# A change to a kernel

A Trainium2 kernel in raw Bass. Each change is traced through the code before it is run; then its result is given, and at the end why.

## The inputs

The reference program's inputs, by name, type and shape:

~~~text
x: float32 [8, 512, 256]
ctx_1024: float32 [8, 512, 256]
mask_Bx1xS2_bf1: bool [8, 1, 512]
L0_xattn_Wk: float32 [256, 256]
L0_xattn_bk: float32 [256]
L0_xattn_Wv: float32 [256, 256]
L0_xattn_bv: float32 [256]
L0_xattn_Wq: float32 [256, 256]
L0_xattn_bq: float32 [256]
L0_xattn_Wo: float32 [256, 256]
L0_xattn_bo: float32 [256]
L0_ffn_ln1_g: float32 [256]
L0_ffn_ln1_b: float32 [256]
L0_ffn_ln2_g: float32 [256]
L0_ffn_ln2_b: float32 [256]
L0_ffn_w_qkv: float32 [256, 768]
L0_ffn_w_o: float32 [256, 256]
L0_ffn_w_gate: float32 [256, 8]
L0_ffn_w1: float32 [8, 256, 1024]
L0_ffn_b1: float32 [8, 1024]
L0_ffn_w2: float32 [8, 1024, 256]
L0_ffn_b2: float32 [8, 256]
L1_xattn_Wq: float32 [256, 256]
L1_xattn_bq: float32 [256]
L1_xattn_Wk: float32 [256, 256]
L1_xattn_bk: float32 [256]
L1_xattn_Wv: float32 [256, 256]
L1_xattn_bv: float32 [256]
L1_ffn_w_gate: int32 [768, 256]
L1_ffn_w_up: int32 [768, 256]
L1_ffn_w_down: int32 [256, 768]
~~~

## The kernel

This version passes the check below. Parts that the changes do not touch are left out, as marked.

~~~python
import numpy as np
import concourse.bass as bass
from concourse import mybir
from contextlib import ExitStack
F32 = mybir.dt.float32
BF16 = mybir.dt.bfloat16
I32 = mybir.dt.int32
U8 = mybir.dt.uint8
U32 = mybir.dt.uint32
F16 = mybir.dt.float16
ALU = mybir.AluOpType
ACT = mybir.ActivationFunctionType
AX = mybir.AxisListType
ds = bass.ds
P = 128
B, S, D = 8, 512, 256
TT = S // P
DC = D // P
H, HD = 16, 16
HP = 32
GH = 4
NG = H // GH
G_ALL = B * NG
EPS = 1e-5
NEG = -1e30
E_N, FF = 8, 1024
FC = FF // P
NT = B * TT
TE = 256
CHOSEN = 2
XSCALE = 16.0
TILES = CHOSEN * B * S // TE + E_N - 1
WSCALE = 64.0
# ... lines 34 to 37 left out
    def __init__(self, eng, sem):
        self.eng, self.sem, self.n = eng, sem, 0
# ... lines 40 to 46 left out
class Ctx:
    def __init__(self, nc, tag, stack):
        self.nc, self.tag, self.stack, self.sems = nc, tag, stack, []
    def sb(self, name, shape, dt=F32):
        return self.stack.enter_context(self.nc.sbuf_tensor(f"{self.tag}_{name}", shape, dt))
    def ps(self, name, shape, dt=F32):
        return self.stack.enter_context(self.nc.psum_tensor(f"{self.tag}_{name}", shape, dt))
    def sem(self, name):
        self.sems.append(self.stack.enter_context(self.nc.semaphore(f"{self.tag}_{name}")))
        return self.sems[-1]
# ... lines 57 to 59 left out
MC = 60000.0
NSC = 1024.0
PRODUCTS = ((0, 0), (0, 1), (1, 0))
LOW, HIGH = 1, 0
def v_at(b, t, h):
    return ((b * TT + t) * H + h) * HC
def v_view(vall):
    return vall[:, 0:B * TT * VROW].rearrange("p (b t h c) -> p b (t h) c", b=B, t=TT, h=H)
def identity(pool, tile, set_done, count):
    pool.memset(tile[:], 0.0).then_inc(set_done, 1)
    pool.wait_ge(set_done, count)
    pool.affine_select(out=tile[:], in_=tile[:], compare_op=ALU.not_equal, fill=1.0, base=0,
                       pattern=[[-1, P]], channel_multiplier=1).then_inc(set_done, 1)
# ... lines 73 to 88 left out
def transposes(pe, psT, src, ident):
    for t in range(TT):
        for d in range(DC):
# ... lines 92 to 98 stand in the diff
    yT = c.sb("yT", [P, 2, DC, S], F16)
    pk = [c.sb(f"pk{p}", [P, 2, 2, DC, S], F16) for p in range(2)]
    wf, w16 = c.sb("wf", [P, DC, 3, D]), c.sb("w16", [P, 2, DC, 3, D], F16)
    bk, bq, bv = c.sb("bk", [P, DC]), c.sb("bq", [P, DC]), c.sb("bv", [P, 2, D])
# ... lines 103 to 109 stand in the diff
    const_in, w_in, m_in, m_out = c.sem("const_in"), c.sem("w_in"), c.sem("m_in"), c.sem("m_out")
    x_in, c_in, qk_out = ([c.sem(f"{n}{p}") for p in range(2)] for n in ("x_in", "c_in", "qk_out"))
    (set_done, m_ready, wh_ready, wl_ready, bias_ready, ch_ready, ctx_ready, x_read, var_ready, va_ready, rstd_ready,
     y_ready, t_ps, yh_ready, yT_ready, k_ps, kh_ready, kl_ready, q_ps, qh_ready, ql_ready, v_ps, v_free) = (
        c.sem(n) for n in ("set_done", "m_ready", "wh_ready", "wl_ready", "bias_ready", "ch_ready", "ctx_ready",
# ... lines 115 to 120 stand in the diff
            def load(n):
                if n >= 2:
                    sp.wait_ge(y_ready, n - 1)
                sp.dma_start(xin[n % 2][:], scr["x_src"][n].rearrange("(t p) d -> p t d", p=P)
                             ).then_inc(x_in[n % 2], 16)
                if n >= 2:
                    sp.wait_ge(ctx_ready, n - 1)
                sp.dma_start(cin[n % 2][:], scr["c_src"][n].rearrange("(c p) s -> p c s", p=P)
                             ).then_inc(c_in[n % 2], 16)
# ... lines 130 to 132 left out
            for tile, src in ((bk[:], w["bk"]), (bq[:], w["bq"]), (bv[:, 0, :], w["bv"]), (bv[:, 1, :], w["bv"])):
                sp.dma_start(tile, src).then_inc(const_in, 16)
            sp.dma_start(m8[:], w["mask"]).then_inc(m_in, 16)
            load(1)
            sp.wait_ge(m_ready, 1)
            sp.dma_start(scr["mask"], row[:]).then_inc(m_out, 16)
            for n in range(B):
                if n + 2 < B:
                    load(n + 2)
                for k, ready in ((KK, kl_ready), (QQ, ql_ready)):
# ... lines 143 to 159 stand in the diff
                if n >= 2:
                    pool.wait_ge(t_ps, n - 1)
# ... lines 162 to 227 left out
        def _(act):
            def context_high(n):
# ... lines 230 to 232 left out
                act.copy(ctx[n % 2][:, HIGH], cin[n % 2][:]).then_inc(ch_ready, 1)
            act.wait_ge(w_in, 48)
            for d in range(DC):
                act.mul(w16[:, HIGH, d], wf[:, d], WS16).then_inc(wh_ready, 1)
            context_high(0)
            act.wait_ge(bias_ready, 2)
            for n in range(B):
                par = n % 2
                if n >= 2:
                    act.wait_ge(qk_out[par], 32 * (n // 2))
# ... lines 243 to 249 left out
                act.mul(yT[:, HIGH].rearrange("p c s -> p (c s)"), psT[:], YS4).then_inc(yh_ready, 1)
                if n + 1 < B:
                    context_high(n + 1)
                for u in range(DC):
                    act.wait_ge(q_ps, n * DC + u + 1)
                    act.activation(pk[par][:, QQ, HIGH, u, :], psQ[u][:], ACT.Identity, bias=bq[:, u:u + 1]
                                   ).then_inc(qh_ready, 1)
# ... lines 257 to 263 stand in the diff
                for u in range(DC):
                    if n > 0:
                        pe.wait_ge(kl_ready, (n - 1) * DC + u + 1)
                    wide(pe, psK[u][:], w16, KK, u, ctx[par]).then_inc(k_ps, 1)
# ... lines 268 to 270 left out
                transposes(pe, psT, y[par], ident[:]).then_inc(t_ps, 1)
# ... lines 272 to 277 left out
                for u in range(DC):
# ... lines 279 to 285 stand in the diff
    pk = [c.sb(f"pk{p}", [P, 2, 2, DC, S], F16) for p in range(2)]
# ... lines 287 to 289 left out
    bk, bq, bv = c.sb("bk", [P, DC]), c.sb("bq", [P, DC]), c.sb("bv", [P, 2, D])
# ... lines 291 to 297 stand in the diff
    x_in, x_out, qk_out = ([c.sem(f"{n}{p}") for p in range(2)] for n in ("x_in", "x_out", "qk_out"))
    (set_done, g_ready, wh_ready, wl_ready, bias_ps, bias_ready, xb_ready, o_ready, xo_ready, x_read, var_ready,
     va_ready, rstd_ready, y_ready, y1_ready, t_ps, t_free, yh_ready, yT_ready, k_ps, kh_ready, kl_ready, q_ps,
     qh_ready, ql_ready, v_ps, v_free) = (
        c.sem(n) for n in ("set_done", "g_ready", "wh_ready", "wl_ready", "bias_ps", "bias_ready", "xb_ready",
# ... lines 303 to 310 left out
    with nc.Block() as block:
        @block.sync
        def _(sp):
            def load(n):
                if n >= 2:
                    sp.wait_ge(xo_ready, 2 * (n - 1))
                sp.dma_start(xin[n % 2][:], scr["x_src"][n].rearrange("(t p) d -> p t d", p=P)
                             ).then_inc(x_in[n % 2], 16)
# ... lines 319 to 326 left out
            for n in range(B):
# ... lines 328 to 330 left out
                for tile, dst in ((xo, scr["x_dst"]), (y1, scr["y_dst"])):
                    sp.dma_start(dst[n].rearrange("(t p) d -> p t d", p=P), tile[n % 2][:]).then_inc(x_out[n % 2], 16)
                for k, ready in ((KK, kl_ready), (QQ, ql_ready)):
# ... lines 334 to 347 stand in the diff
                pool.wait_ge(x_in[n % 2], 16 * (n // 2 + 1))
                pool.tensor_tensor(xin[n % 2][:], xin[n % 2][:], bo[:].unsqueeze(1).to_broadcast([P, TT, D]), ALU.add
# ... lines 350 to 352 left out
            for n in range(B):
# ... lines 354 to 360 left out
                for k, tile, ready in ((1, y, y_ready), (0, y1, y1_ready)):
# ... lines 362 to 365 left out
                                                  rstd[:, k, t:t + 1], ALU.subtract, ALU.mult)
# ... lines 367 to 372 stand in the diff
                par = n % 2
# ... lines 374 to 437 left out
        def _(act):
# ... lines 439 to 450 left out
            for n in range(B):
# ... lines 452 to 458 left out
                if n >= 2:
                    act.wait_ge(qk_out[par], 32 * (n // 2))
# ... lines 461 to 466 left out
        def _(pe):
            def turn(m):
                if m == 1:
                    pe.wait_ge(o_ready, 1)
                elif m >= 2:
                    pe.wait_ge(yT_ready, m - 1)
                transposes(pe, psT, oall[:, m], ident[:]).then_inc(t_ps, 1)
            def out_proj(m):
# ... lines 475 to 479 left out
                for v in range(2):
                    for t in (2 * v, 2 * v + 1):
                        for d in range(DC):
# ... lines 483 to 489 stand in the diff
                for u in range(DC):
# ... lines 491 to 501 left out
            for n in range(B):
# ... lines 503 to 505 left out
                transposes(pe, psT, y[n % 2], ident[:]).then_inc(t_ps, 1)
# ... lines 507 to 515 left out
                if n + 2 < B:
                    turn(n + 2)
                for k, psX, made, low in ((KK, psK, k_ps, kl_ready), (QQ, psQ, q_ps, ql_ready)):
                    for u in range(DC):
# ... lines 520 to 557 stand in the diff
        c.sem(n) for n in ("s_ps", "s_free", "e_ps", "p_ready", "pv_done", "part_done", "nparts_ready", "nT_ps",
                           "nrow_ready", "oT_ready", "o_ps", "rc_ready", "on_ready"))
    ZROWS = TILES * TE // G_ALL
    ZR = 3
    assert ZROWS * G_ALL == TILES * TE and ZROWS % ZR == 0
# ... lines 563 to 646 stand in the diff
                if G + 1 < G_ALL:
                    shift_rows(G + 1)
# ... lines 649 to 733 stand in the diff
                    shifted(G, j)
                    if G + LA < G_ALL:
                        score(G + LA, j)
                    if j == 1 and G > 0:
# ... lines 738 to 753 stand in the diff
                act.wait_ge(pv_done, TT * (G + 1))
                if G >= 2:
                    act.wait_ge(o_ps, G - 1)
                act.copy(oT[G % 2][:], psO[:]).then_inc(oT_ready, 1)
# ... lines 758 to 837 stand in the diff
    xres = c.sb("xres", [P, TT, D])
# ... lines 839 to 841 left out
    ident = c.sb("ident", [P, P])
# ... lines 843 to 855 left out
    const_in, set_done = c.sem("const_in"), c.sem("set_done")
    x_in, xfs_out, gate_out, ob_out = ([c.sem(f"{n}{p}") for p in range(2)] for n in (
        "x_in", "xfs_out", "gate_out", "ob_out"))
    (stats_done, agg_done, u_ps, o_ready, x_used, v_ps, v_free, var_ready, rstd_ready, y_ready, hi_ready, xfs_ready, tr_ps, yT_ready, logit_ready,
     exp_ready, gates_ready, gT_ps, gT_ready, ob_ready, pe_done, own, l_ps, l_free) = (
        c.sem(n) for n in ("stats_done", "agg_done", "u_ps", "o_ready", "x_used", "v_ps", "v_free", "var_ready", "rstd_ready", "y_ready", "hi_ready",
# ... lines 862 to 874 left out
    with nc.Block() as block:
        @block.sync
        def _(sp):
            def load(n, par):
                if not is_(n, 0, 1):
                    sp.wait_ge(x_used, n - 1)
                for tile, src in ((yin, scr["y1"]), (xin, scr["x1"])):
                    sp.dma_start(tile[par][:], src[ds(n, 1)].rearrange("o (t p) d -> p (o t) d", p=P)
                                 ).then_inc(x_in[par], 16)
# ... lines 884 to 1043 left out
            def turn(m):
                if m >= 1:
                    pe.wait_ge(o_ready, m)
                transposes(pe, psU, oall[:, m], ident[:]).then_inc(u_ps, 1)
# ... lines 1048 to 1102 left out
    first = c.sb("first", [P, NT, E_N])
    second = c.sb("second", [P, NT, E_N])
# ... lines 1105 to 1117 left out
    slot_f, slot = c.sb("slot_f", [P, CHOSEN, NT]), c.sb("slot", [P, CHOSEN, NT], U32)
    gsel = c.sb("gsel", [P, CHOSEN, NT])
    identh = c.sb("identh", [P, P], F16)
# ... lines 1121 to 1126 left out
    hb = hf[:].rearrange("p f t -> p (f t)").bitcast(F16)
# ... lines 1128 to 1137 left out
        c.sem(n) for n in ("gr_in", "set_done", "sel_ready", "cum_ps", "slot_ready", "slot_out", "xs_out",
                           "hi_done", "w_ready", "own", "x_ps", "x_ready", "h_ps", "h_free", "hl_ready",
                           "y_ps", "y_free"))
# ... lines 1141 to 1170 left out
            def load(s, q):
                e = sp.value_load(emap[0:1, ds(s, 1)], min_val=0, max_val=E_N - 1)
                if not (isinstance(s, int) and s < 2):
                    sp.wait_ge(x_ps, s - 1)
                    sp.wait_ge(h_free, (s - 1) * FC + 8)
                sp.dma_start(b1[q][:], scr["b1"][ds(e, 1)].rearrange("o p f -> p (o f)")).then_inc(xt_in[q], 16)
                sp.dma_start(xt[q][:], scr["xs"][ds(s * TE, TE)].rearrange("(h p) c -> p h c", p=P)
                             ).then_inc(xt_in[q], 16)
# ... lines 1179 to 1319 left out
            def transpose(s, q):
                pe.wait_ge(xt_in[q], (s - q) * 16 + 32)
                if not (isinstance(s, int) and s < 2):
                    pe.wait_ge(x_ready, s - 1)
                for ch in range(2 * DC):
                    for h in range(2):
                        last = pe.transpose(psX[q][:, ch * TE + h * P:ch * TE + (h + 1) * P],
                                            xt[q][:, h, ch * P:(ch + 1) * P], identh[:])
                last.then_inc(x_ps, 1)
# ... lines 1329 to 1388 left out
    identh = c.sb("identh", [P, P], F16)
# ... lines 1390 to 1402 left out
    pr = c.sb("pr", [P, TT, S])
# ... lines 1404 to 1410 left out
    top, nmax, tot, rec = (c.sb(n, [P, TT]) for n in ("top", "nmax", "tot", "rec"))
# ... lines 1412 to 1419 left out
        c.sem(n) for n in ("t_free", "exp_done", "ph_ready", "kqh_ready", "ctxh_ready", "vh_ready", "yah_ready",
                           "yfh_ready", "silu_done", "hh_ready", "wh_ready"))
    max_ready, pl_ready, kq_ready, ctx_ready, v_ready, ya_ready, yf_ready, hl_ready, w_ready = (
        c.sem(n) for n in ("max_ready", "pl_ready", "kq_ready", "ctx_ready", "v_ready", "ya_ready", "yf_ready",
                           "hl_ready", "w_ready"))
    wf_ready, vf_ready, yaf_ready, yff_ready, h_ready, b_free, x_used, yg_used, xo_ready = (
        c.sem(n) for n in ("wf_ready", "vf_ready", "yaf_ready", "yff_ready", "h_ready", "b_free", "x_used",
                           "yg_used", "xo_ready"))
    set_done, bias_ready, var_ready, rstd_ready, dve_own, pool_own = (
        c.sem(n) for n in ("set_done", "bias_ready", "var_ready", "rstd_ready", "dve_own", "pool_own"))
# ... lines 1430 to 1888 left out
            def transpose(parts, unit, ready, count):
                pe.wait_ge(ready, count)
                if not is_(unit, 0):
                    pe.wait_ge(t_free, unit)
                for r in range(2):
                    for d in range(DC):
                        for t in range(TT):
                            at = (r * DC + d) * S + t * P
                            last = pe.transpose(psT[:, at:at + P], parts[:, r, t, d * P:(d + 1) * P], identh[:])
                last.then_inc(t_ps, 1)
# ... lines 1899 to 1982 left out
def build(nc, a, out):
    def scratch(name, shape, dt=F32):
        return nc.dram_tensor(f"s_{name}", shape, dt).ap()
    qk0, qk1 = (scratch(f"qk{k}", [B, 2, 2, D, S], F16) for k in range(2))
    mask = scratch("mask", [B, S], F16)
    x1, y1, base = (scratch(n, [B, S, D]) for n in ("x1", "y1", "base"))
    xfs = scratch("xfs", [B, S, 2 * D], F16)
    gates = scratch("gates", [B, P, TT, 2, E_N])
    xs = scratch("xs", [TILES * TE, 2 * D], F16)
# ... lines 1992 to 1996 left out
    def phase(tag, run, *args):
        with ExitStack() as stack:
            c = Ctx(nc, tag, stack)
            run(nc, c, *args)
            for sem in c.sems:
                nc.sync.sem_clear(sem)
            nc.all_engine_barrier()
# ... lines 2004 to 2019 stand in the diff
              {"x1": x1, "y1": y1, "base": base, "xfs": xfs, "gates": gates}, oall)
    phase("ex", phase_experts, {"w1": a["w1"], "w2": a["w2"], "b1": a["b1"], "xfs": xfs, "gates": gates, "xs": xs,
# ... lines 2022 to 2027 left out
def kernel(**inputs):
# ... lines 2029 to 2031 left out
    order = np.array([(blk * 8 + 2 * hh + e) * HD + d
# ... lines 2033 to 2054 left out
    for name, v in arrays.items():
        feed[f"in_{name}"] = np.ascontiguousarray(v)
        args[name] = nc.dram_tensor(f"in_{name}", v.shape, mybir.dt.from_np(v.dtype), kind="ExternalInput").ap()
# ... lines 2058 to 2060 left out
~~~

## The check

Each version is built for the chip and then run in the instruction-level simulator with its race detector on. The run must end, and the outputs must be finite and agree with the reference within bounds. A version can fail by a data race, a semaphore race, a deadlock, NaN or inf, wrong values, a read of memory that it has not written, or a refusal by the build. The simulator fills memory that was never written with NaN and refuses most reads of bytes that still belong to an earlier tile.

## Change 1, to the kernel above

~~~diff
--- before.py
+++ after.py
@@ -92,7 +92,34 @@
             last = pe.transpose(psT[:, d * S + t * P:d * S + (t + 1) * P], src[:, t, d * P:(d + 1) * P], ident)
     return last
 KK, QQ, VV = 0, 1, 2
-def phase_first(nc, c, w, scr, vall):
+KROWS = 3 * HD
+EROWS = KROWS + 3
+RT = 64
+SLOTS = 4
+NHB = 2 * B
+class Heads:
+    def __init__(self, nc, stack):
+        def tile(name, shape, dt=F32):
+            return stack.enter_context(nc.sbuf_tensor(name, shape, dt))
+        self.k = [tile(f"K6_{s}", [P, GH, S], F16) for s in range(SLOTS)]
+        self.q = [tile(f"Q6_{s}", [P, GH, S], F16) for s in range(SLOTS)]
+        self.ident, self.identh = tile("ident", [P, P]), tile("identh", [P, P], F16)
+        self.idm, self.cmq, self.cmk = (tile(n, [P, 3, P], F16) for n in ("idm", "cmq", "cmk"))
+        self.in_ = [stack.enter_context(nc.semaphore(f"heads_in{s}")) for s in range(SLOTS)]
+    def load(self, sp, hb, e, qk, mask):
+        s, b, blk, at = hb % SLOTS, hb // 2, hb % 2, e * RT
+        src = qk[b].rearrange("k r (u d e h) s -> k r u e d (h s)", u=DC, e=2, h=GH)
+        for kq, tile, first, mid, second in ((KK, self.k[s], LOW, HD, HIGH), (QQ, self.q[s], HIGH, 2 * HD, LOW)):
+            for part, lo, hi in ((first, 0, mid), (second, mid, KROWS)):
+                run = src[kq, part, blk, e]
+                if hi - lo > HD:
+                    run = run.unsqueeze(0).to_broadcast([2, HD, GH * S])
+                sp.dma_start(tile[at + lo:at + hi].rearrange("p h n -> p (h n)"), run).then_inc(self.in_[s], 16)
+        if mask is not None:
+            sp.dma_start(self.k[s][at + KROWS:at + KROWS + 1, :, :],
+                         mask[b:b + 1, :].unsqueeze(1).to_broadcast([1, GH, S])).then_inc(self.in_[s], 16)
+LOADS0, LOADS1 = 10, 8
+def phase_first(nc, c, w, scr, vall, heads):
     xin, y = ([c.sb(f"{n}{p}", [P, TT, D]) for p in range(2)] for n in ("xin", "y"))
     cin = [c.sb(f"cin{p}", [P, DC, S]) for p in range(2)]
     ctx = [c.sb(f"ctx{p}", [P, 2, DC, S], F16) for p in range(2)]
@@ -103,7 +130,7 @@
     stats = [c.sb(f"stats{p}", [P, TT, 6]) for p in range(2)]
     mv = [c.sb(f"mv{p}", [P, TT, 2]) for p in range(2)]
     va, rstd, power = c.sb("va", [P, TT]), c.sb("rstd", [P, TT]), c.sb("power", [P, TT])
-    ident = c.sb("ident", [P, P])
+    ident = heads.ident
     m8, row = c.sb("m8", [B, S], U8), c.sb("row", [B, S], F16)
     psT = c.ps("psT", [P, DC * S])
     psK, psQ, psV = ([c.ps(f"{n}{k}", [P, S]) for k in range(2)] for n in ("psK", "psQ", "psV"))
@@ -115,6 +142,7 @@
                            "x_read", "var_ready", "va_ready", "rstd_ready", "y_ready", "t_ps", "yh_ready", "yT_ready",
                            "k_ps", "kh_ready", "kl_ready", "q_ps", "qh_ready", "ql_ready", "v_ps", "v_free"))
     QS, KS = WS16 * YS4, WS16
+    n_set = 7 + 2 * SLOTS
     with nc.Block() as block:
         @block.sync
         def _(sp):
@@ -143,17 +171,28 @@
                     sp.wait_ge(ready, DC * (n + 1))
                     sp.dma_start(scr["qk"][n, k].rearrange("r (u p) s -> p r u s", p=P), pk[n % 2][:, k]
                                  ).then_inc(qk_out[n % 2], 16)
+                if n >= B - SLOTS:
+                    hb = n - (B - SLOTS)
+                    sp.wait_ge(qk_out[hb // 2], 32)
+                    sp.wait_ge(m_out, 16)
+                    sp.wait_ge(set_done, n_set)
+                    for e in range(2):
+                        heads.load(sp, hb, e, scr["qk"], scr["mask"])
             for p in range(2):
                 sp.wait_ge(qk_out[p], 32 * (B // 2))
-            sp.wait_ge(m_out, 16)
         @block.gpsimd
         def _(pool):
-            identity(pool, ident, set_done, 1)
+            identity(pool, heads.identh, set_done, 1)
+            identity(pool, ident, set_done, 3)
             pool.memset(v_view(vall)[:, :, :, HD], 1.0).then_inc(set_done, 1)
             pool.memset(vall[:, B * TT * VROW:], 0.0).then_inc(set_done, 1)
             pool.memset(power[:], -0.5).then_inc(set_done, 1)
-            pool.wait_ge(set_done, 5)
+            for s in range(SLOTS):
+                pool.memset(heads.k[s][:], NSC).then_inc(set_done, 1)
+            pool.wait_ge(set_done, 7 + SLOTS)
             for n in range(B):
+                if n < SLOTS:
+                    pool.memset(heads.q[n][:], MC).then_inc(set_done, 1)
                 pool.wait_ge(va_ready, n + 1)
                 pool.tensor_tensor(rstd[:], va[:], power[:], ALU.pow).then_inc(rstd_ready, 1)
                 pool.wait_ge(rstd_ready, n + 1)
@@ -257,7 +296,7 @@
         @block.tensor
         def _(pe):
             pe.wait_ge(wl_ready, DC)
-            pe.wait_ge(set_done, 5)
+            pe.wait_ge(set_done, 7)
             for n in range(B):
                 par = n % 2
                 pe.wait_ge(ctx_ready, n + 1)
@@ -279,7 +318,7 @@
                     if n > 0:
                         pe.wait_ge(ql_ready, (n - 1) * DC + u + 1)
                     wide(pe, psQ[u][:], w16, QQ, u, yT).then_inc(q_ps, 1)
-def phase_second(nc, c, w, scr, vall, oall):
+def phase_second(nc, c, w, scr, vall, oall, heads):
     xin, xo, y, y1 = ([c.sb(f"{n}{p}", [P, TT, D]) for p in range(2)] for n in ("xin", "xo", "y", "y1_"))
     yT = c.sb("yT", [P, 2, DC, S], F16)
     oT = [c.sb(f"oT{p}", [P, DC, S]) for p in range(2)]
@@ -291,7 +330,7 @@
     stats = [c.sb(f"stats{p}", [P, TT, 6]) for p in range(2)]
     mv = [c.sb(f"mv{p}", [P, TT, 2]) for p in range(2)]
     va, rstd, power = c.sb("va", [P, 2, TT]), c.sb("rstd", [P, 2, TT]), c.sb("power", [P, 2, TT])
-    ident = c.sb("ident", [P, P])
+    ident = heads.ident
     psT = c.ps("psT", [P, DC * S])
     psK, psQ, psV = ([c.ps(f"{n}{k}", [P, S]) for k in range(2)] for n in ("psK", "psQ", "psV"))
     const_in, w_in, wo_in = c.sem("const_in"), c.sem("w_in"), c.sem("wo_in")
@@ -334,14 +373,18 @@
                     sp.wait_ge(ready, DC * (n + 1))
                     sp.dma_start(scr["qk"][n, k].rearrange("r (u p) s -> p r u s", p=P), pk[n % 2][:, k]
                                  ).then_inc(qk_out[n % 2], 16)
+                if n >= B - SLOTS:
+                    hb = n - (B - SLOTS)
+                    sp.wait_ge(qk_out[hb // 2], 32)
+                    sp.wait_ge(set_done, 2 + SLOTS)
+                    for e in range(2):
+                        heads.load(sp, hb, e, scr["qk"], None)
             for p in range(2):
                 sp.wait_ge(qk_out[p], 32 * (B // 2))
                 sp.wait_ge(x_out[p], 32 * (B // 2))
         @block.gpsimd
         def _(pool):
-            identity(pool, ident, set_done, 1)
             pool.memset(power[:], -0.5).then_inc(set_done, 1)
-            pool.wait_ge(set_done, 3)
             pool.wait_ge(const_in, 48)
             pool.tensor_copy(lnx[:], lnb[:].unsqueeze(2).to_broadcast([P, DC, P])).then_inc(set_done, 1)
             def residual(n):
@@ -367,6 +410,8 @@
                     last.then_inc(ready, 1)
                 if n + 2 < B:
                     residual(n + 2)
+                if n < SLOTS:
+                    pool.memset(heads.q[n][:], 0.0).then_inc(set_done, 1)
         @block.vector
         def _(dve):
             def residual(n):
@@ -483,7 +528,7 @@
                             last = pe.matmul(psV[v][:, (t % 2) * D:(t % 2 + 1) * D], oT[m % 2][:, d, t * P:(t + 1) * P],
                                              wo[:, d, :], start=d == 0, stop=d == DC - 1)
                     last.then_inc(v_ps, 1)
-            pe.wait_ge(set_done, 4)
+            pe.wait_ge(set_done, 2)
             turn(0)
             pe.wait_ge(w_in, 48)
             for k in (KK, QQ):
@@ -520,38 +565,26 @@
                         if n > 0:
                             pe.wait_ge(low, (n - 1) * DC + u + 1)
                         wide(pe, psX[u][:], w16, k, u, yT).then_inc(made, 1)
-def phase_attention(nc, c, causal, scr, vall, oall):
-    SLOTS = 4
-    NHB = 2 * B
+def phase_attention(nc, c, causal, scr, vall, oall, heads):
     LA = 2
     U = GH * TT
-    NP_BUF = 8
-    RT = 64
-    K6 = [c.sb(f"K6_{s}", [P, GH, S], F16) for s in range(SLOTS)]
-    Q6 = [c.sb(f"Q6_{s}", [P, GH, S], F16) for s in range(SLOTS)]
-    NM_BUF = 4
+    NP_BUF, NE, NM_BUF = 12, 3, 4
+    K6, Q6, ident, identh, idm, cmq, cmk = (heads.k, heads.q, heads.ident, heads.identh, heads.idm, heads.cmq,
+                                            heads.cmk)
     nm = [c.sb(f"nm{s}", [P, TT, 2, 2]) for s in range(NM_BUF)]
-    nparts = [c.sb(f"nparts{s}", [P, TT, 2, 4], F16) for s in range(2)]
+    nparts = [c.sb(f"nparts{s}", [P, TT * 2, 2, 2], F16) for s in range(2)]
     nrow = [c.sb(f"nrow{s}", [8, S], F16) for s in range(2)]
     prob = [c.sb(f"prob{s}", [P, S]) for s in range(NP_BUF)]
     oT = [c.sb(f"oT{s}", [P, S]) for s in range(2)]
-    identh, ident = c.sb("identh", [P, P], F16), c.sb("ident", [P, P])
     rc = [c.sb(f"rc{s}", [P, TT * GH]) for s in range(2)]
-    rowk, rowq = c.sb("rowk", [3, GH, S], F16), c.sb("rowq", [1, GH, S], F16)
-    if causal:
-        idm, cmq, cmk = (c.sb(n, [P, 3, P], F16) for n in ("idm", "cmq", "cmk"))
-    NS, NE = 4, 2
-    psS = c.ps("psS", [P, NS, S])
+    psS = c.ps("psS", [P, 4, S])
+    psSh = psS[:, :, :].bitcast(F16)
     psE = [c.ps(f"psE{k}", [P, S]) for k in range(NE)]
-    psO, psM = c.ps("psO", [P, S]), c.ps("psM", [P, S])
-    psMh = psM[:, :].bitcast(F16)
-    KROWS = 3 * HD
+    psO = c.ps("psO", [P, S])
     SROWS = KROWS + (0 if causal else 1)
-    EROWS = KROWS + 3
     ESC = 0.25 / (WS16 * YS4 * WS16 * (YS4 if causal else 1.0))
-    set_done, rows_set = c.sem("set_done"), c.sem("rows_set")
-    rows_in = [c.sem(f"rows_in{s}") for s in range(SLOTS)]
-    g_in = [c.sem(f"g_in{s}") for s in range(SLOTS)]
+    qk, mask = scr["qk"], scr["mask"]
+    N_LOAD, loaded_before = (LOADS1, 16 * LOADS0 * (NHB // SLOTS)) if causal else (LOADS0, 0)
     nrow_in = [c.sem(f"nrow_in{s}") for s in range(2)]
     (s_ps, s_free, e_ps, p_ready, pv_done, part_done, nparts_ready, nT_ps, nrow_ready, oT_ready, o_ps, rc_ready,
      on_ready) = (
@@ -563,84 +596,70 @@
     if causal:
         zero = c.sb("zero", [ZROWS // ZR, ZR * 2 * D], F16)
         zero_set, zero_out = c.sem("zero_set"), c.sem("zero_out")
-    N_LOAD = 8 if causal else 10
+    else:
+        mask_set = c.sem("mask_set")
     def slot(G):
         return (G // 2) % SLOTS
-    def pair_of(G, c4):
-        return (G % 2) * 2 + c4 // 2
-    def t_scores(j):
-        return TT - 1 - j // GH if causal else j // GH
-    n_set = 4 + (12 if causal else 0)
+    def pair_of(G, i):
+        return (G % 2) * 2 + i
+    def s_width(t):
+        return (t + 1) * P if causal else S
+    def e_width(t):
+        return S - t * P if causal else S
+    order = list(range(TT - 1, -1, -1)) if causal else list(range(TT))
+    pairs = []
+    for t in order:
+        pairs += [(t, i) for i in range(2)] if 2 * s_width(t) > S else [(t, None)]
+    NPAIR = len(pairs)
+    EARLY = 4
+    units = []
+    for t in range(TT):
+        units += [(t, (e, e + 2)) for e in range(2)] if 2 * e_width(t) <= S else [(t, (h,)) for h in range(GH)]
+    NU = len(units)
+    def unit_of(t, c4):
+        return units.index(next(u for u in units if u[0] == t and c4 in u[1]))
+    def misc(k):
+        return ("misc", k, 0)
+    uses = []
+    for g in range(G_ALL + LA):
+        if g < G_ALL:
+            uses += [("pair", g, p) for p in range(EARLY)]
+        if g >= 1:
+            uses.append(misc(g - LA))
+        if g < G_ALL:
+            uses += [("pair", g, p) for p in range(EARLY, NPAIR)]
+    uses.append(misc(G_ALL))
+    place = {u: k for k, u in enumerate(uses)}
+    def banks(use):
+        return 2 * (place[use] % 2)
     with nc.Block() as block:
         @block.gpsimd
         def _(pool):
-            pool.memset(ident[:], 0.0).then_inc(set_done, 1)
-            pool.memset(identh[:], 0.0).then_inc(set_done, 1)
             if causal:
-                pool.memset(idm[:], 0.0).then_inc(set_done, 1)
-                pool.memset(cmq[:], 0.0).then_inc(set_done, 1)
-                pool.memset(cmk[:], 0.0).then_inc(set_done, 1)
                 pool.memset(zero[:], 0.0).then_inc(zero_set, 1)
-            pool.wait_ge(set_done, 5 if causal else 2)
-            for tile in (ident, identh):
-                pool.affine_select(out=tile[:], in_=tile[:], compare_op=ALU.not_equal, fill=1.0, base=0,
-                                   pattern=[[-1, P]], channel_multiplier=1).then_inc(set_done, 1)
-            if causal:
-                for v in range(3):
-                    at = (v - 1) * RT
-                    pool.affine_select(out=idm[:, v, :], in_=idm[:, v, :], compare_op=ALU.not_equal, fill=MC, base=at,
-                                       pattern=[[-1, P]], channel_multiplier=1).then_inc(set_done, 1)
-                    pool.affine_select(out=cmq[:, v, :], in_=cmq[:, v, :], compare_op=ALU.is_ge, fill=-MC, base=at,
-                                       pattern=[[-1, P]], channel_multiplier=1).then_inc(set_done, 1)
-                    pool.affine_select(out=cmk[:, v, :], in_=cmk[:, v, :], compare_op=ALU.is_ge, fill=-MC, base=-at,
-                                       pattern=[[1, P]], channel_multiplier=-1).then_inc(set_done, 1)
+                return
+            pool.memset(idm[:], 0.0).then_inc(mask_set, 1)
+            pool.memset(cmq[:], 0.0).then_inc(mask_set, 1)
+            pool.memset(cmk[:], 0.0).then_inc(mask_set, 1)
+            pool.wait_ge(mask_set, 3)
+            for v in range(3):
+                at = (v - 1) * RT
+                pool.affine_select(out=idm[:, v, :], in_=idm[:, v, :], compare_op=ALU.not_equal, fill=MC, base=at,
+                                   pattern=[[-1, P]], channel_multiplier=1)
+                pool.affine_select(out=cmq[:, v, :], in_=cmq[:, v, :], compare_op=ALU.is_ge, fill=-MC, base=at,
+                                   pattern=[[-1, P]], channel_multiplier=1)
+                pool.affine_select(out=cmk[:, v, :], in_=cmk[:, v, :], compare_op=ALU.is_ge, fill=-MC, base=-at,
+                                   pattern=[[1, P]], channel_multiplier=-1)
         @block.sync
         def _(sp):
-            def load(hb):
-                s, b, blk = hb % SLOTS, hb // 2, hb % 2
-                if hb >= SLOTS:
-                    sp.wait_ge(p_ready, (2 * (hb - SLOTS) + 2) * U)
-                src = scr["qk"][b].rearrange("k r (u d e h) s -> k r u e d (h s)", u=DC, e=2, h=GH)
-                for e in range(2):
-                    at = e * RT
-                    for kq, tile, first, n_first, second in ((KK, K6[s], LOW, 1, HIGH), (QQ, Q6[s], HIGH, 2, LOW)):
-                        mid = at + n_first * HD
-                        end = at + KROWS
-                        for part, lo, hi in ((first, at, mid), (second, mid, end)):
-                            m = (hi - lo) // HD
-                            dst = tile[lo:hi].rearrange("p h n -> p (h n)")
-                            run = src[kq, part, blk, e]
-                            if m > 1:
-                                run = run.unsqueeze(0).to_broadcast([m, HD, GH * S])
-                            sp.dma_start(dst, run).then_inc(g_in[s], 16)
-                    if not causal:
-                        sp.dma_start(K6[s][at + KROWS:at + KROWS + 1, :, :],
-                                     scr["mask"][b:b + 1, :].unsqueeze(1).to_broadcast([1, GH, S])
-                                     ).then_inc(g_in[s], 16)
             def shift_rows(G):
                 s, p0 = slot(G), (G % 2) * 2
                 sp.wait_ge(nrow_ready, G + 1)
-                for x in range(2):
-                    for r in range(2):
-                        at = (1 - x) * RT + KROWS + 1 + r
-                        row = r * 4 + x * 2
-                        sp.dma_start(Q6[s][at:at + 1, p0:p0 + 2, :], nrow[G % 2][row:row + 2, :]
-                                     ).then_inc(nrow_in[G % 2], 16)
-            load(0)
-            sp.wait_ge(rows_set, 2)
-            for s in range(SLOTS):
                 for e in range(2):
-                    at = e * RT + KROWS
-                    if causal:
-                        sp.dma_start(K6[s][at:at + 3], rowk[:]).then_inc(rows_in[s], 16)
-                    else:
-                        sp.dma_start(K6[s][at + 1:at + 3], rowk[1:3]).then_inc(rows_in[s], 16)
-                    sp.dma_start(Q6[s][at:at + 1], rowq[:]).then_inc(rows_in[s], 16)
-                if s == 0:
-                    load(1)
+                    at = e * RT + KROWS + 1
+                    sp.dma_start(Q6[s][at:at + 2, p0:p0 + 2, :], nrow[G % 2][4 * e:4 * e + 4, :]
+                                 ).then_inc(nrow_in[G % 2], 16)
             shift_rows(0)
-            load(2)
-            load(3)
             if causal:
                 sp.wait_ge(zero_set, 1)
             for G in range(G_ALL):
@@ -649,85 +668,93 @@
                 if causal:
                     sp.dma_start(scr["xs"][G * ZROWS:(G + 1) * ZROWS].rearrange("(p r) c -> p (r c)", r=ZR), zero[:]
                                  ).then_inc(zero_out, 16)
-                if G % 2 == 0 and G >= 2 and G // 2 + SLOTS - 1 < NHB:
-                    load(G // 2 + SLOTS - 1)
+                if G >= 2 and G // 2 + SLOTS - 1 < NHB:
+                    if G % 2 == 0:
+                        sp.wait_ge(p_ready, G * NU)
+                    heads.load(sp, G // 2 + SLOTS - 1, G % 2, qk, mask)
             if causal:
                 sp.wait_ge(zero_out, 16 * G_ALL)
         @block.tensor
         def _(pe):
+            def banks_free(use):
+                if place[use] < 2:
+                    return
+                kind, g, p = uses[place[use] - 2]
+                if kind == "pair":
+                    pe.wait_ge(s_free, g * NPAIR + p + 1)
+                    return
+                if g >= 1:
+                    pe.wait_ge(on_ready, g)
+                if g + 1 < G_ALL:
+                    pe.wait_ge(nrow_ready, g + 2)
             def score(G, j):
-                i = G * U + j
-                t, c4 = t_scores(j), 2 * (j % GH // 2) + 1 - j % 2
-                e = c4 % 2
-                s, pr, at = slot(G), pair_of(G, c4), e * RT
-                n = (t + 1) * P if causal else S
-                if i >= NS:
-                    pe.wait_ge(s_free, i // 2 * 2 + 2 - NS)
-                last = pe.matmul(psS[:, i % NS, 0:n], Q6[s][at:at + SROWS, pr, t * P:(t + 1) * P],
+                t, i, e = order[j // GH], j % GH // 2, 1 - j % 2
+                p = next(k for k, (pt, pi) in enumerate(pairs) if pt == t and pi in (i, None))
+                n, first = s_width(t), j % 2 == 0 and (i == 0 or pairs[p][1] is not None)
+                use, s, pr, at = ("pair", G, p), slot(G), pair_of(G, i), e * RT
+                if first:
+                    banks_free(use)
+                bank, col = banks(use) + e, i * n if pairs[p][1] is None else 0
+                last = pe.matmul(psS[:, bank, col:col + n], Q6[s][at:at + SROWS, pr, t * P:(t + 1) * P],
                                  K6[s][at:at + SROWS, pr, 0:n], start=True, stop=not causal)
                 if causal:
                     for u in range(2):
-                        last = pe.matmul(psS[:, i % NS, t * P:n], idm[at:at + RT, u + 1 - e, :],
-                                         cmq[at:at + RT, u + 1 - e, :],
-                                         start=False, stop=u == 1)
+                        last = pe.matmul(psS[:, bank, col + t * P:col + n], idm[at:at + RT, u + 1 - e, :],
+                                         cmq[at:at + RT, u + 1 - e, :], start=False, stop=u == 1)
                 last.then_inc(s_ps, 1)
             def shifted(G, j):
-                i = G * U + j
-                t, c4 = j // GH, j % GH
-                e = c4 % 2
-                s, pr, at = slot(G), pair_of(G, c4), e * RT
-                q0 = t * P if causal else 0
-                if i >= NE:
-                    pe.wait_ge(p_ready, i + 1 - NE)
-                last = pe.matmul(psE[i % NE][:, 0:S - q0], K6[s][at:at + EROWS, pr, t * P:(t + 1) * P],
-                                 Q6[s][at:at + EROWS, pr, q0:S], start=True, stop=not causal)
+                t, c4, e = j // GH, j % GH, j % 2
+                s, pr, at, w = slot(G), pair_of(G, c4 // 2), e * RT, e_width(t)
+                k = unit_of(t, c4)
+                unit, col = G * NU + k, units[k][1].index(c4) * w
+                if col == 0 and unit >= NE:
+                    pe.wait_ge(p_ready, unit + 1 - NE)
+                last = pe.matmul(psE[unit % NE][:, col:col + w], K6[s][at:at + EROWS, pr, t * P:(t + 1) * P],
+                                 Q6[s][at:at + EROWS, pr, S - w:S], start=True, stop=not causal)
                 if causal:
                     for u in range(2):
-                        last = pe.matmul(psE[i % NE][:, 0:P], idm[at:at + RT, u + 1 - e, :],
-                                         cmk[at:at + RT, u + 1 - e, :],
-                                         start=False, stop=u == 1)
+                        last = pe.matmul(psE[unit % NE][:, col:col + P], idm[at:at + RT, u + 1 - e, :],
+                                         cmk[at:at + RT, u + 1 - e, :], start=False, stop=u == 1)
                 last.then_inc(e_ps, 1)
             def weigh(G, t):
-                q0 = t * P if causal else 0
+                w = e_width(t)
                 if t == 0:
                     pe.wait_ge(oT_ready, G)
-                pe.wait_ge(p_ready, G * U + (t + 1) * GH)
+                pe.wait_ge(p_ready, G * NU + unit_of(t, GH - 1) + 1)
                 for c4 in range(GH):
-                    at = v_at(G // NG, t, (G % NG) * GH + c4)
-                    last = pe.matmul(psO[c4 * HP:(c4 + 1) * HP, q0:S], vall[:, at:at + HP],
-                                     prob[(t * GH + c4) % NP_BUF][:, 0:S - q0], start=t == 0, stop=t == TT - 1)
+                    k = unit_of(t, c4)
+                    at, col = v_at(G // NG, t, (G % NG) * GH + c4), units[k][1].index(c4) * w
+                    last = pe.matmul(psO[c4 * HP:(c4 + 1) * HP, S - w:S], vall[:, at:at + HP],
+                                     prob[(G * NU + k) % NP_BUF][:, col:col + w], start=t == 0, stop=t == TT - 1)
                 last.then_inc(pv_done, 1)
-            def maxima(G):
-                pe.wait_ge(nparts_ready, G + 1)
-                if G in (1, 2):
-                    pe.wait_ge(nrow_ready, G)
-                elif G >= 3:
-                    pe.wait_ge(on_ready, G - 2)
-                for t in range(TT):
-                    last = pe.transpose(psMh[0:8, t * P:(t + 1) * P],
-                                        nparts[G % 2][:, t].rearrange("p r y -> p (r y)"), identh[:])
-                last.then_inc(nT_ps, 1)
-            def turn(G):
-                pe.wait_ge(oT_ready, G + 1)
-                pe.wait_ge(nrow_ready, min(G + 3, G_ALL))
-                if G >= G_ALL - 2:
-                    pe.wait_ge(on_ready, G)
-                for t in range(TT):
-                    last = pe.transpose(psM[:, t * P:(t + 1) * P], oT[G % 2][:, t * P:(t + 1) * P], ident[:])
-                last.then_inc(o_ps, 1)
+            def turn(k):
+                use = misc(k)
+                banks_free(use)
+                if k + 1 < G_ALL:
+                    G = k + 1
+                    pe.wait_ge(nparts_ready, G + 1)
+                    for t in range(TT):
+                        last = pe.transpose(psSh[0:8, banks(use) + 1, t * P:(t + 1) * P],
+                                            nparts[G % 2][:, 2 * t:2 * t + 2].rearrange("p x r i -> p (x r i)"),
+                                            identh[:])
+                    last.then_inc(nT_ps, 1)
+                if k >= 1:
+                    G = k - 1
+                    pe.wait_ge(oT_ready, G + 1)
+                    for t in range(TT):
+                        last = pe.transpose(psS[:, banks(use), t * P:(t + 1) * P], oT[G % 2][:, t * P:(t + 1) * P],
+                                            ident[:])
+                    last.then_inc(o_ps, 1)
             def loaded(G):
-                s = slot(G)
-                pe.wait_ge(g_in[s], 16 * N_LOAD * (G // 2 // SLOTS + 1))
-                pe.wait_ge(rows_in[s], 64)
-            pe.wait_ge(set_done, n_set)
-            loaded(0)
+                pe.wait_ge(heads.in_[slot(G)], loaded_before + 16 * N_LOAD * (G // 2 // SLOTS + 1))
             for G in range(LA):
+                loaded(G)
                 for j in range(U):
                     score(G, j)
-                    if G == 1 and j == 5:
-                        maxima(0)
+                    if G == 1 and j == 7:
+                        turn(-1)
             for G in range(G_ALL):
-                pe.wait_ge(nrow_in[G % 2], 64 * (G // 2 + 1))
+                pe.wait_ge(nrow_in[G % 2], 32 * (G // 2 + 1))
                 if G + LA < G_ALL:
                     loaded(G + LA)
                 for j in range(U):
@@ -738,16 +765,14 @@
                         weigh(G - 1, TT - 1)
                     elif j == 5:
                         weigh(G, 0)
-                        if G + 1 < G_ALL:
-                            maxima(G + 1)
+                    elif j == 7:
+                        turn(G)
                     elif j == 9:
                         weigh(G, 1)
-                        if G > 0:
-                            turn(G - 1)
                     elif j == 13:
                         weigh(G, 2)
             weigh(G_ALL - 1, TT - 1)
-            turn(G_ALL - 1)
+            turn(G_ALL)
         @block.scalar
         def _(act):
             def evacuate(G):
@@ -758,80 +783,75 @@
             def shift_rows(G):
                 act.wait_ge(nT_ps, G + 1)
                 if G >= 2:
-                    act.wait_ge(nrow_in[G % 2], 64 * (G // 2))
-                act.copy(nrow[G % 2][:], psMh[0:8, 0:S]).then_inc(nrow_ready, 1)
+                    act.wait_ge(nrow_in[G % 2], 32 * (G // 2))
+                act.copy(nrow[G % 2][:], psSh[0:8, banks(misc(G - 1)) + 1, 0:S]).then_inc(nrow_ready, 1)
             shift_rows(0)
             for G in range(G_ALL):
-                for j in range(U):
-                    i = G * U + j
-                    t = j // GH
-                    n = S - t * P if causal else S
-                    act.wait_ge(e_ps, i + 1)
-                    if i >= NP_BUF:
-                        act.wait_ge(pv_done, i // GH - 1)
-                    act.activation(prob[j % NP_BUF][:, 0:n], psE[i % NE][:, 0:n], ACT.Exp, scale=ESC
+                for k, (t, members) in enumerate(units):
+                    unit, w = G * NU + k, len(members) * e_width(t)
+                    if k == 8 and G + 1 < G_ALL:
+                        shift_rows(G + 1)
+                    act.wait_ge(e_ps, G * U + t * GH + members[-1] + 1)
+                    if unit >= NP_BUF:
+                        g, old = divmod(unit - NP_BUF, NU)
+                        act.wait_ge(pv_done, TT * g + units[old][0] + 1)
+                    act.activation(prob[unit % NP_BUF][:, 0:w], psE[unit % NE][:, 0:w], ACT.Exp, scale=ESC
                                    ).then_inc(p_ready, 1)
-                    if j == 2 and G > 0:
+                    if k == 2 and G > 0:
                         evacuate(G - 1)
-                    if j == 7 and G + 1 < G_ALL:
-                        shift_rows(G + 1)
             evacuate(G_ALL - 1)
         @block.vector
         def _(dve):
-            dve.memset(rowk[:], NSC).then_inc(rows_set, 1)
-            dve.memset(rowq[:], 0.0 if causal else MC)
-            dve.wait_ge(rows_set, 1)
-            dve.memset(rowk[0:1], 0.0).then_inc(rows_set, 1)
-            def top(G, m):
-                i = G * U + 2 * m
-                t = t_scores(2 * m)
-                n = (t + 1) * P if causal else S
-                if m == 0 and G >= NM_BUF:
+            def top(G, p):
+                t, i = pairs[p]
+                at, n = banks(("pair", G, p)), s_width(t)
+                if p == 0 and G >= NM_BUF:
                     dve.wait_ge(nparts_ready, G - NM_BUF + 1)
-                dve.wait_ge(s_ps, i + 2)
-                dve.tensor_reduce(nm[G % NM_BUF][:, t, :, m % 2], psS[:, i % NS:i % NS + 2, 0:n], axis=AX.X,
-                                  op=ALU.max, negate=True).then_inc(s_free, 2)
+                dve.wait_ge(s_ps, G * U + order.index(t) * GH + (GH if i is None else 2 * i + 2))
+                if i is None:
+                    dve.tensor_reduce(nm[G % NM_BUF][:, t], psS[:, at:at + 2, 0:2 * n]
+                                      .rearrange("p x (i n) -> p x i n", i=2), axis=AX.X, op=ALU.max,
+                                      negate=True).then_inc(s_free, 1)
+                else:
+                    dve.tensor_reduce(nm[G % NM_BUF][:, t, :, i], psS[:, at:at + 2, 0:n], axis=AX.X, op=ALU.max,
+                                      negate=True).then_inc(s_free, 1)
             def shift(G, k):
-                src = nm[G % NM_BUF][:].rearrange("p t x i -> p t (x i)")
+                src = nm[G % NM_BUF][:].rearrange("p t x i -> p (t x) i")
                 dst = nparts[G % 2]
                 if k == 0:
-                    dve.wait_ge(s_free, (G + 1) * U)
+                    dve.wait_ge(s_free, (G + 1) * NPAIR)
                     if G >= 2:
                         dve.wait_ge(nT_ps, G - 1)
                     dve.tensor_scalar(dst[:, :, HIGH], src, 1.0 / NSC, None, ALU.mult).then_inc(part_done, 1)
                 else:
                     dve.wait_ge(part_done, G + 1)
-                    dve.scalar_tensor_tensor(out=dst[:, :, LOW], in0=src, scalar=1.0 / NSC,
-                                             in1=dst[:, :, HIGH],
+                    dve.scalar_tensor_tensor(out=dst[:, :, LOW], in0=src, scalar=1.0 / NSC, in1=dst[:, :, HIGH],
                                              op0=ALU.mult, op1=ALU.subtract).then_inc(nparts_ready, 1)
-            def normalise(G, k):
-                den = psM[:].rearrange("p (m c) -> p m c", c=HP)
-                if k == 0:
-                    dve.wait_ge(o_ps, G + 1)
-                    dve.reciprocal(rc[G % 2][:], den[:, :, HD]).then_inc(rc_ready, 1)
-                else:
-                    dve.wait_ge(rc_ready, G + 1)
-                    g = G % NG
-                    dve.tensor_tensor(oall[:, G // NG, :, g * GH * HD:(g + 1) * GH * HD]
-                                      .rearrange("p t (c d) -> p t c d", c=GH),
-                                      den[:, :, 0:HD].rearrange("p (t c) d -> p t c d", c=GH),
-                                      rc[G % 2][:].rearrange("p (t c) -> p t c", c=GH).unsqueeze(3)
-                                      .to_broadcast([P, TT, GH, HD]), ALU.mult).then_inc(on_ready, 1)
+            def normalise(G):
+                den = psS[:, banks(misc(G + 1)), :].rearrange("p (m c) -> p m c", c=HP)
+                g = G % NG
+                dve.wait_ge(o_ps, G + 1)
+                dve.reciprocal(rc[G % 2][:], den[:, :, HD]).then_inc(rc_ready, 1)
+                dve.wait_ge(rc_ready, G + 1)
+                dve.tensor_tensor(oall[:, G // NG, :, g * GH * HD:(g + 1) * GH * HD]
+                                  .rearrange("p t (c d) -> p t c d", c=GH),
+                                  den[:, :, 0:HD].rearrange("p (t c) d -> p t c d", c=GH),
+                                  rc[G % 2][:].rearrange("p (t c) -> p t c", c=GH).unsqueeze(3)
+                                  .to_broadcast([P, TT, GH, HD]), ALU.mult).then_inc(on_ready, 1)
             for G in range(LA):
-                for m in range(U // 2):
-                    top(G, m)
-                    if G == 1 and m < 2:
-                        shift(0, m)
+                for p in range(NPAIR):
+                    top(G, p)
+                    if G == 1 and p < 2:
+                        shift(0, p)
             for G in range(G_ALL):
-                for m in range(U // 2):
+                for p in range(NPAIR):
                     if G + LA < G_ALL:
-                        top(G + LA, m)
-                    if m < 2 and G + 1 < G_ALL:
-                        shift(G + 1, m)
-                    if m in (5, 6) and G > 0:
-                        normalise(G - 1, m - 5)
-            normalise(G_ALL - 1, 0)
-            normalise(G_ALL - 1, 1)
+                        top(G + LA, p)
+                    if p < 2 and G + 1 < G_ALL:
+                        shift(G + 1, p)
+                    if p == EARLY - 1 and G > 0:
+                        normalise(G - 1)
+            normalise(G_ALL - 1)
 def phase_gates(nc, c, w, scr, oall):
     xin, yin, y, base, ob = ([c.sb(f"{n}{p}", [P, TT, D]) for p in range(2)] for n in ("xin", "yin", "y", "base", "ob"))
     oT = [c.sb(f"oT{p}", [P, DC, S]) for p in range(2)]
@@ -2004,16 +2024,17 @@
     with ExitStack() as kept:
         vall = kept.enter_context(nc.sbuf_tensor("vall", [P, B * TT * VROW + HP], F32))
         oall = kept.enter_context(nc.sbuf_tensor("oall", [P, B, TT, D], F32))
+        heads = Heads(nc, kept)
         phase("t0", phase_first,
               {"wk": chunks(a["wk0"]), "wq": chunks(a["wq0"]), "wv": chunks(a["wv0"]), "bk": a["bk0"], "bq": a["bq0"],
                "bv": a["bv0"].partition_broadcast(P), "mask": a["mask"]},
-              {"x_src": a["x"], "c_src": a["ctxT"], "qk": qk0, "mask": mask}, vall)
-        phase("a0", phase_attention, False, {"qk": qk0, "mask": mask}, vall, oall)
+              {"x_src": a["x"], "c_src": a["ctxT"], "qk": qk0, "mask": mask}, vall, heads)
+        phase("a0", phase_attention, False, {"qk": qk0, "mask": mask}, vall, oall, heads)
         phase("t1", phase_second,
               {"wk": chunks(a["wk1"]), "wq": chunks(a["wq1"]), "wv": chunks(a["wv1"]), "wo": chunks(a["wo0"]),
                "bo": a["bo0"].partition_broadcast(P), "lng": a["g1"], "lnb": a["be1"]},
-              {"x_src": a["x"], "x_dst": x1, "y_dst": y1, "qk": qk1}, vall, oall)
-        phase("a1", phase_attention, True, {"qk": qk1, "xs": xs}, vall, oall)
+              {"x_src": a["x"], "x_dst": x1, "y_dst": y1, "qk": qk1}, vall, oall, heads)
+        phase("a1", phase_attention, True, {"qk": qk1, "mask": None, "xs": xs}, vall, oall, heads)
         phase("t2", phase_gates,
               {"wo": chunks(a["wo1"]), "lng": a["g2"].partition_broadcast(P), "lnb": a["be2"].partition_broadcast(P),
                "wg": chunks(a["wg"]), "b2": a["b2"]},
~~~

### Trace

1. Hunks in order.
 - New `Heads`: `K6_*`/`Q6_*` tiles, identities, `idm/cmq/cmk` and `heads_in*` now live across phases.
 - `phase_first`: shared `ident`, `n_set = 15`, heads loads on SP, m_out wait moved, new memsets, PE wait 5 to 7.
 - `phase_second`: shared `ident`, loads on SP, q memsets to 0, waits 3 and 4 removed or lowered.
 - `phase_attention`: `psM` gone, `psS` shared through `uses`, `psE` has 3 banks, `prob` 12 buffers, `nparts` relaid, paired reductions, packed exps, `turn` merges the transposes.
 - `build`: `heads` allocated and passed.

2. Space. K and Q cost 8 x 4096 = 32768 B, identities 768 B, masks 2304 B: 35840 B kept per partition. `oall` is 32768 B. The listed t0 tiles come to about 68 KiB and the listed t1 tiles to about 62 KiB. HC is left out, so the total cannot be formed exactly, nor can that of the gates phase. PSUM in attention: 4 + 3 + 1 = 8 banks, exactly the eight that the Trainium skill's PSUM page gives.

3. t0 `set_done`. `identity(...,1)` makes 2, `identity(...,3)` makes 4, two vall memsets 6, power 7, four K memsets 11, four Q memsets 15. PE's 7 covers `ident`; pool's own `7 + SLOTS` = 11 covers power; SP's 15 covers every K and Q memset before a load. The Q memsets stand in pool trips 0 to 3, SP waits in trip 4, so no cycle.

4. t0 loads. At n=4, hb=0, `wait_ge(qk_out[0], 32)` looks weak with n=2 and n=4 stores also on that semaphore. Could they fill the count? ACT waits `qk_out[par] >= 32 * (n // 2)` before it rewrites `pk`, and SP stores n=2 only after `kl_ready` of n=2. The count 32 therefore belongs to n=0. hb=2 at n=6 uses `qk_out[1]` alike. `m_out` is still awaited before the mask is read and the semaphore cleared.

5. `heads.in_` counts. Per e: two K, two Q, one mask DMA = 5, so 10 per head block, 8 in a1. Each slot gets 4 loads for a0, the first of them in t0: 640, which is `loaded_before`. PE waits 160, 320, 480, 640, then 768 onward. The semaphore is not in `c.sems`, so loads in flight over the phase end keep their increments. A reload is issued only after PE met the previous count.

6. Constant rows. K is filled with 1024, then rows 0..47 and 48 (mask) are loaded, leaving 49 and 50 at NSC. Q row 48 is MC in a0. In t1 Q becomes 0, so the stale finite mask in K row 48 contributes 0; old `rowk[0:1]` and `rowq` were 0 too. Rows 49, 50 of Q come from `shift_rows` before `shifted` reads them.

7. t1 waits. `power` is now read by pool's pow with no direct pool wait. Is that a same-engine stale read? `set_done` reaches 2 with power and `lnx`; PE waits 2 before `turn(0)` and so before all out projections; the power-dependent `va_ready` chain is downstream of those projections, though its middle lines are left out. By the printed lines that orders the read. SP's `2 + SLOTS` = 6 matches 2 + 4; pool trip 3 needs x load 5, needed before SP trip 4. Any use of `set_done` by other engines would be in left-out lines.

8. Mask constants. The a0 pool waits `mask_set >= 3`, then runs nine `affine_select` with no increment; first readers are in a1. What orders them? The end of the `nc.Block()`, `all_engine_barrier` and the whole of t1 lie between. Whether the block end drains pool is not printed. This stays a residual risk.

9. Pair tables. Non-causal: widths 512, NPAIR 8, NU 16. Causal: order 3,2,1,0, widths 512, 384, 256, 128, so pairs 2+2+1+1 = 6 and units 4+4+2+2 = 12. `EARLY = 4` covers j 0..7 in both modes. `uses` is thus g0 pairs, four g1 pairs, misc(-1), the rest; PE issues `turn(-1)` after j=7 of G=1 and `turn(G)` after `score(G+2,7)`: same order. The tail misc(30), misc(31), misc(32) matches too.

10. `banks_free`. A pair waits for `g * NPAIR + p + 1` reductions, each now incrementing 1. After misc(k), the wait is `on_ready >= k` and `nrow_ready >= k + 2`; `normalise(k-1)` and `shift_rows(k+1)` produce just those. Middle trip, non-causal G=5: `score(7,10)` needs `nrow_ready >= 7`; ACT does it at k=8 after exps 0..7, whose `shifted` matmuls precede `turn(5)`. DVE does `normalise(4)` at p=3, before anything PE still withholds. No cycle. Last: `turn(32)` needs `on_ready >= 30` and `nrow_ready >= 32`, both reached.

11. Bank conflicts. The Trainium skill's PSUM page makes writes from different row tiles of one tiling mode into one bank and quadrant at the same time an error. Scores use `banks(use) + e`; packed units `(e, e + 2)` share e, so each bank sees one row tile. Packed start flags clear bits only after the earlier group closed, so its data stand. ACT reads bank +1 of a misc use, DVE bank +0, while PE waits for both before reuse.

12. Exps. Unit u uses psE u%3 and waits `p_ready >= u - 2`. Causal unit 8 is written at j=8 and j=10; ACT waits for `members[-1]` = 2, count 11 in the group. Prob slot u-12: causal G=1 k=10 needs `pv_done` 4, from `weigh(0,3)` at j=1; non-causal unit 12 needs 1, from j=5. `weigh(G,2)` causal waits unit 9 + 1 = 10. All precede their users.

13. Row mapping. Old x=0 meant e=1, hence `(1 - x) * RT`; now the bank index is e, so x=e. Transposed rows are x*4 + r*2 + i, and SP moves `nrow[4e:4e+4]` to `[2,2,512]`: partition r, pair i. Are unequal DMA dims accepted? The printed K load already pairs `[32, 2048]` with `[2, 16, 2048]`, a case of equal element order. Two DMAs give 32 per G, matching `32 * (G // 2 + 1)`.

14. Buffers. `shift(G)` waits `nT_ps >= G - 1`, turn(G-2) having supplied it; `top(G,0)` waits `nparts_ready >= G - 3`. The `reciprocal` and multiply wait through `rc_ready`. SP reloads slot 0 at G=2 and G=3 after `p_ready >= 2 * NU`, covering both readers. `shift_rows(8)` at G=7 follows `p_ready >= 6 * NU`; `shift_rows(31)` follows 24 * NU, past G=23.

15. Weighing. No fault emerges. The riskiest new access is PE's reuse of `psS` after a misc use, closed by `pe.wait_ge(on_ready, g)` with `pe.wait_ge(nrow_ready, g + 2)`. What remains is unseen: the drain behind step 8 and the omitted space of the gates phase. The forecast is a pass.

Verdict before the run: it passes the check (chance of passing: 80 in 100).

### Result

The version passed the check. It also gave the right result on a Trainium2 chip.

## Why change 1 passed

A near version failed with a data race:

~~~text
PsumBankConflict: PSUM bank conflict (core 0): PE WRITE(a1_psE2) and the earlier PE WRITE(a1_psE2) both use PSUM bank 6, partitions 0-31, and nothing orders them: the earlier instruction is PE instruction #2985 and engine PE is only synchronized with PE instructions through #2978. PSUM collision: two Tensor Engine matmuls from different row tiles (stationary operands at SBUF partitions 0 and 64, tiling mode 64x128) write the same PSUM bank quadrant (partitions 0-127 and 0-127) without ordering. The PE array runs different row tiles of one tiling mode concurrently; on trn2 this is NRT error 1004 (PSUM_COLLISION) at 4 or more fp32 columns per matmul and silently wrong sums at 1-2 columns.
[cut]
~~~

From that version to this one:

~~~diff
--- before.py
+++ after.py
@@ -615,9 +615,8 @@
     units = []
     for t in range(TT):
-        n = max(1, S // e_width(t))
-        units += [(t, h, n) for h in range(0, GH, n)]
+        units += [(t, (e, e + 2)) for e in range(2)] if 2 * e_width(t) <= S else [(t, (h,)) for h in range(GH)]
     NU = len(units)
     def unit_of(t, c4):
-        return next(k for k, (ut, h, n) in enumerate(units) if ut == t and h <= c4 < h + n)
+        return units.index(next(u for u in units if u[0] == t and c4 in u[1]))
     def misc(k):
         return ("misc", k, 0)
@@ -708,5 +707,5 @@
                 s, pr, at, w = slot(G), pair_of(G, c4 // 2), e * RT, e_width(t)
                 k = unit_of(t, c4)
-                unit, col = G * NU + k, (c4 - units[k][1]) * w
+                unit, col = G * NU + k, units[k][1].index(c4) * w
                 if col == 0 and unit >= NE:
                     pe.wait_ge(p_ready, unit + 1 - NE)
@@ -725,5 +724,5 @@
                 for c4 in range(GH):
                     k = unit_of(t, c4)
-                    at, col = v_at(G // NG, t, (G % NG) * GH + c4), (c4 - units[k][1]) * w
+                    at, col = v_at(G // NG, t, (G % NG) * GH + c4), units[k][1].index(c4) * w
                     last = pe.matmul(psO[c4 * HP:(c4 + 1) * HP, S - w:S], vall[:, at:at + HP],
                                      prob[(G * NU + k) % NP_BUF][:, col:col + w], start=t == 0, stop=t == TT - 1)
@@ -789,9 +788,9 @@
             shift_rows(0)
             for G in range(G_ALL):
-                for k, (t, h, n) in enumerate(units):
-                    unit, w = G * NU + k, n * e_width(t)
+                for k, (t, members) in enumerate(units):
+                    unit, w = G * NU + k, len(members) * e_width(t)
                     if k == 8 and G + 1 < G_ALL:
                         shift_rows(G + 1)
-                    act.wait_ge(e_ps, G * U + t * GH + h + n)
+                    act.wait_ge(e_ps, G * U + t * GH + members[-1] + 1)
                     if unit >= NP_BUF:
                         g, old = divmod(unit - NP_BUF, NU)
~~~

The easiest place to break is the packing of two causal `psE` outputs into one bank. Heads alternate between stationary rows 0 and 64, through `e = j % 2` and `at = e * RT`. The rule comes from the message and from the Trainium skill's PSUM page: different row tiles of one tiling mode must not write one bank quadrant unordered, since the PE array may run them at the same time.

The near version used `n = max(1, S // e_width(t))` and consecutive heads. At t=2 that packs heads 0 and 1, and at t=3 all four, so partitions 0 and 64 meet in one bank. Only `col == 0` waits on `p_ready`, so the second head has no ordering.

The message names `a1_psE2`, bank 6. The pair is likely in unit 8 of G=0, because 8 % 3 is 2 and it is the first mixed unit. The message does not name the heads.

This version packs `(t, (e, e + 2))`: heads 0 and 2, or 1 and 3. Each packed unit keeps one `at`, and its `idm` mask matmuls use the same rows. A bank changes parity only between units, for example unit 0 to unit 3 in `psE0`. There `pe.wait_ge(p_ready, unit + 1 - NE)` orders the change behind the exp.

The trace in hindsight. The forecast was right. Step 11 decided it: it names the row-tile rule and sees that packed units share e. Its "so each bank sees one row tile" is false for `psE` over time: `psE0` takes unit 0 (e=0) and unit 3 (e=1), and the `p_ready` wait quoted in step 12 closes that.

Step 14 is false in "turn(G-2) having supplied it": `turn(k)` brings `nT_ps` to k + 2, so G - 1 comes from turn(G-3).

Step 15 ranks `psS` reuse as riskiest, while the near run broke in `psE`. Step 7 leaned on left-out lines. The pass settles the space doubt of step 2 and the DMA shapes of step 13. The drain doubt of step 8 caused no fault in the passing run, and the printed part of the near version's message does not name it; the rule itself stays unprinted.

To carry over. When several small matmul outputs of one tiling mode are packed into one PSUM bank quadrant, check that all members of a pack have stationary operands at the same start partition, or that a wait or an explicit drain orders those with different ones, within a pack and between packs.
